# A change to a kernel

A Trainium2 kernel in raw Bass. Each change is traced through the code before it is run; then its result is given, and at the end why.

## The inputs

From the reference program:

~~~python
kernel_name = 'mk_gnn_preln_d1_gnn_r64_1d5726'
~~~

The reference program's inputs, by name, type and shape:

~~~text
x: float32 [50000, 128]
src: int32 [25000]
dst: int32 [25000]
edge_attr_42: float32 [25000, 42]
edge_weight: float32 [25000]
node_vec: float32 [50000]
L0_gnn_w_rel1: float32 [10, 128, 128]
L0_gnn_root1: float32 [128, 128]
L0_gnn_b1: float32 [128]
L0_gnn_w_rel2: float32 [10, 128, 128]
L0_gnn_root2: float32 [128, 128]
L0_gnn_b2: float32 [128]
~~~

## The kernel

This version passes the check below. Parts that the changes do not touch are left out, as marked.

~~~python
import concourse.bass as bass
from concourse import mybir
from contextlib import ExitStack, nullcontext
F32, I32, U8 = mybir.dt.float32, mybir.dt.int32, mybir.dt.uint8
ALU, ACT, AX = mybir.AluOpType, mybir.ActivationFunctionType, mybir.AxisListType
P = 128
N, C, E, R = 50000, 128, 25000, 10
ATTR, REL0 = 42, 16
EPS = 1e-5
K = 8
HT = K // 2
HC = HT * C
GROUP = K * P
J = -(-E // P)
TAIL_P, TAIL_J = E // J, E % J
JH = J // 2
NG = -(-N // GROUP)
OVER = (NG * GROUP - N) // K
USED = (E + R * (P - 1)) // P
TILES = -(-USED // K) * K
EG = TILES // K
LAST = USED - (EG - 1) * K
SLOTS = TILES * P
HR = TILES // 2
SPARE = 2 * GROUP
KEY = 1 << 16
PADKEY = R * KEY
TROWS = -(-(SLOTS + 2) // P) * P
SKIP = 1 << 20
LATE = 3
assert J % 2 == 0 and JH < TAIL_J and (NG * GROUP - N) % K == 0 and NG % 4 == 1 and EG % 2 == 0 and 2 * (EG - 2) == NG - 1 and HR <= P
def wait(eng, sem, value):
    if not (isinstance(value, int) and value <= 0):
        eng.wait_ge(sem, value)
def alone(eng, ticks):
    eng.sem_inc(ticks, 1)
class Own:
    def __init__(self, eng, sem):
        self.eng, self.sem, self.base, self.n = eng, sem, 0, 0
    def done(self, ins):
        ins.then_inc(self.sem, 1)
        self.n += 1
        self.eng.wait_ge(self.sem, self.base + self.n)
    def mark(self, ins):
        ins.then_inc(self.sem, 1)
        self.n += 1
        return self.n
    def until(self, n):
        self.eng.wait_ge(self.sem, self.base + n)
    def enter(self, i, per):
        self.start = self.base + self.n if self.n or isinstance(self.base, int) else self.start
        self.base, self.per, self.n = self.start + i * per, per, 0
    def leave(self, times):
        assert self.n == self.per, (self.n, self.per)
        self.base, self.n = self.start + times * self.per, 0
def build(nc, x, src, dst, attr, w_rel1, root1, b1, w_rel2, root2, b2, out):
    ctx = ExitStack()
    with ctx:
        def sb(name, shape, dt=F32):
            return ctx.enter_context(nc.sbuf_tensor(name, shape, dt))
        def sem(name):
            return ctx.enter_context(nc.semaphore(name))
        def dram(name, shape, dt=F32):
            return nc.dram_tensor(name, shape, dt, kind="Internal").ap()
# ... lines 65 to 72 left out
        msg2 = sb("msg2", [P, TILES, C])
        scratch = msg2[:, :, :].rearrange("p t c -> p (t c)")
        at = [0]
        def carve(n, dt=F32):
            at[0] += n
            assert at[0] <= TILES * C
            v = scratch[:, at[0] - n:at[0]]
            return v if dt is F32 else v.bitcast(dt)
# ... lines 81 to 95 left out
        def halves(dt=F32):
            return carve(2 * P, dt).rearrange("p (h i) -> p h i", h=2)
# ... lines 98 to 107 left out
        rel_c, power, flag = carve(TILES), carve(TILES), carve(TILES)
        flag_f, packed, packed_f = carve(EG), carve(TILES), carve(TILES // HT)
        shift4, full, full_f, full_n = carve(TILES), carve(LAST), carve(1), carve(1)
        rec_first = carve(2 * K * 2).rearrange("p (k c) -> p k c", c=2)
# ... lines 112 to 114 left out
        high_i, high, open_end, meet = carve(K, I32), carve(K), carve(K), carve(1)
        top = carve(1)
        below, over = (carve(2 * K * K).rearrange("p (t u) -> p t u", t=K) for _ in range(2))
        same_b = carve(2 * P // 4, U8).rearrange("p (h i) -> p h i", h=2)
        src_all, aim_all = sb("src_all", [P, TILES + 2 * K], I32), sb("aim_all", [P, TILES], I32)
        rc_all = sb("rc_all", [P, TILES])
        rels = sb("rels", [1, TILES // HT], I32)
        starts = sb("starts", [1, EG + 3], I32)
        mask = sb("mask", [P, EG, GROUP], U8)
        g_idx, s_idx = sb("g_idx", [P, 2, K], I32), sb("s_idx", [P, 2, K], I32)
        eg, eh = sb("eg", [P, 2, K, C]), sb("eh", [P, 2, K, C])
        ehT = eh[:, :, :, :].rearrange("p a k c -> p a (k c)")
        sums = sb("sums", [P, 2, GROUP])
        msg = sb("msg", [P, 2, K, C])
        dx = sb("dx", [P, K, C])[:, :, :]
        x_ring = [dx, msg[:, 0], eg[:, 0], eg[:, 1]]
        dh = sb("dh", [P, 2, K, C])
        dT = sb("dT", [P, 2, GROUP])
        do = sb("do", [P, 2, K, C])
        d_st = e_st = sb("d_st", [P, K, 6])
        d_mv, e_mv = sb("d_mv", [P, 2, K, 2]), sb("e_mv", [P, 2, K, 2])
        d_neg, d_sd, d_rs = sb("d_neg", [P, 2, K]), sb("d_sd", [P, 2, K]), sb("d_rs", [P, 2, K])
        e_neg, e_sd, e_rs = sb("e_neg", [P, 2, K]), sb("e_sd", [P, 2, K]), sb("e_rs", [P, 2, K])
        ps = [ctx.enter_context(nc.psum_tensor(f"bank{n}", [P, HC], F32)) for n in range(8)]
        Td, Te, Md, Me = ps[0:2], ps[2:4], ps[4:6], ps[6:8]
        S = {}
        for name in ("rec_out attr_in attr_in2 ids_in consts_in made pads_set filled spare_zero rec_ready offs sorted "
                     "last_in p1_done cur_in m_in keys_in tops_t tops_in tops_b src_T metaT mask_out meta x_kept d2_x "
                     "d1_mean d1_std d1_relu d1_T d1_hT d1_M d1_evac "
                     "next e1_mean e1_std e1_par e1_relu e1_T e1_scan e1_M e1_evac "
                     "d2_T d2_hT d2_M d2_evac e2_relu e2_T e2_scan e2_M e2_evac staged "
                     "dve_own pool_own dve_ticks pool_ticks").split():
            S[name] = sem(name)
        S["d1_in"] = [sem(f"d1_in{n}") for n in range(4)]
        for name in "d1_stored e1_in mask_in e1_add d2_p d2_stored e2_in e2_add".split():
            S[name] = [sem(f"{name}{n}") for n in range(2)]
        block = ctx.enter_context(nc.Block())
        def rows(a, g):
            base = g * GROUP if not isinstance(g, int) else min(g * GROUP, N - GROUP)
            return a[bass.ds(base, GROUP), :].rearrange("(p k) c -> p (k c)", k=K)
        def flat(t, par):
            return t[:, par, :, :].rearrange("p k c -> p (k c)")
        def kept(j):
            return msg2[:, bass.ds(j * K, K), :]
        def shifted(by):
            return [table[by + h * HR * P:by + (h + 1) * HR * P, :].rearrange("(t i) c -> t (i c)", i=P)
                    for h in range(2)]
        @block.sync
        def _(sp):
            whole = TAIL_P // 16 * 16
            def load_edges(a, t, j0, j1, done):
                v = a[0:TAIL_P * J].rearrange("(p j) a -> p j a", j=J)[:, j0:j1].rearrange("p j a -> p (j a)")
                for p in (slice(0, whole), slice(whole, TAIL_P)):
                    sp.dma_start(t[p, j0:j1].rearrange("p j a -> p (j a)"), v[p]).then_inc(S[done], 16)
                tail = a[TAIL_P * J + j0:min(TAIL_P * J + j1, E)].rearrange("(p j) a -> p (j a)", p=1)
                sp.dma_start(t[TAIL_P:TAIL_P + 1, j0:min(j1, TAIL_J)].rearrange("p j a -> p (j a)"),
                             tail).then_inc(S[done], 16)
# ... lines 172 to 175 left out
            load_edges(dst, dst_i0.unsqueeze(2), 0, J, "ids_in")
            sp.wait_ge(S["pads_set"], 3)
            sp.dma_start(table.rearrange("(p j) c -> p (j c)", p=P),
                         fill.rearrange("p j c -> p (j c)")).then_inc(S["filled"], 16)
            for t in (pre1, out):
                sp.dma_start(t[N:N + SPARE, :].rearrange("(p k) c -> p (k c)", p=P),
                             zeros).then_inc(S["spare_zero"], 16)
            for t, a in ((w1, w_rel1), (w2, w_rel2)):
                sp.dma_start(t.rearrange("c (r o) -> c r o", r=R),
                             a.rearrange("r c o -> c r o")).then_inc(S["consts_in"], 16)
            for t, a in ((r1, root1), (r2, root2), (b1c, b1.unsqueeze(1)),
                         (b2b, b2.partition_broadcast(P))):
                sp.dma_start(t[:, :], a).then_inc(S["consts_in"], 16)
            def load1(g, q):
                wait(sp, S["d1_relu"], 2 * g - 6)
                sp.dma_start(x_ring[q].rearrange("p k c -> p (k c)"), rows(x, g)).then_inc(S["d1_in"][q], 16)
            def own_rows(g):
                return slice(OVER if isinstance(g, int) and g == NG - 1 else 0, P)
            def store1(g, par):
                sp.wait_ge(S["d1_evac"], 2 * g + 2)
                sp.dma_start(rows(pre1, g)[own_rows(g)],
                             flat(do, par)[own_rows(g)]).then_inc(S["d1_stored"][par], 16)
            def quad1(i, more=4):
                for q in range(4):
                    if q < more:
                        load1(4 * i + 4 + q, q)
                    store1(4 * i + q, q % 2)
            for q in range(4):
                load1(q, q)
            quad1(0)
            with sp.Fori(1, NG // 4 - 1) as i:
                quad1(i)
            quad1(NG // 4 - 1, more=1)
            store1(NG - 1, 0)
            sp.wait_ge(S["rec_out"], 16 * J)
            for t, by in ((cur, 1), (prev, 0), (nxt, 2)):
                for h, v in enumerate(shifted(by)):
                    sp.dma_start(t[0:HR, h].rearrange("p i c -> p (i c)"), v).then_inc(S["cur_in" if by == 1 else "m_in"], 16)
            tile_recs = table[1:1 + SLOTS, :].rearrange("(t i) c -> t i c", i=P)
            for t, i, before in ((rec_first[0:EG, K:2 * K], 0, 0), (rec_first[1:EG, 0:K], 0, 1),
                                 (rec_last[0:EG], P - 1, 0)):
                v = tile_recs[0:(EG - before) * K, i, :].rearrange("(e k) c -> e k c", k=K)
                sp.dma_start(t, v).then_inc(S["keys_in"], 16)
            sp.wait_ge(S["meta"], 1)
            for h in range(2):
                sp.dma_start(mask_d[h * HR:(h + 1) * HR, :], same_b[0:HR, h, :]).then_inc(S["mask_out"], 16)
            sp.wait_ge(S["mask_out"], 32)
            def masks1(i):
                for par in range(2):
                    e = 2 * i + par
                    wait(sp, S["e1_scan"], 2 * e - 2)
                    v = mask_d[bass.ds(e * K, K), :].rearrange("t i -> (t i)").partition_broadcast(P)
                    sp.dma_start(mask[:, bass.ds(e, 1), :].rearrange("p e i -> p (e i)"),
                                 v).then_inc(S["mask_in"][par], 16)
            def load_x(j):
                sp.dma_start(dx.rearrange("p k c -> p (k c)"), rows(x, 2 * j)).then_inc(S["d2_x"], 16)
            def keep_x(j, g):
                sp.dma_start(kept(j).rearrange("p k c -> p (k c)"), rows(x, g)).then_inc(S["x_kept"], 16)
            masks1(0)
            sp.wait_ge(S["meta"], 3)
            sp.wait_ge(S["spare_zero"], 32)
            with sp.Fori(1, EG // 2) as i:
                masks1(i)
                keep_x(2 * i - 2, 4 * i - 3)
                keep_x(2 * i - 1, 4 * i - 1)
            keep_x(EG - 1, NG - 1)
            load_x(0)
            sp.wait_ge(S["p1_done"], 1)
            def load_p(g, par):
                wait(sp, S["d2_T"], 2 * g - 2)
                sp.dma_start(flat(dh, par), rows(pre1, g)).then_inc(S["d2_p"][par], 16)
            def store2(g, par):
                sp.wait_ge(S["d2_evac"], 2 * g + 2)
                sp.dma_start(rows(out, g)[own_rows(g)],
                             flat(do, par)[own_rows(g)]).then_inc(S["d2_stored"][par], 16)
            def step2(j, more=True):
                load_p(2 * j + 2, 0)
                store2(2 * j, 0)
                if more:
                    load_x(j + 1)
                if more:
                    load_p(2 * j + 3, 1)
                store2(2 * j + 1, 1)
            for par in range(2):
                load_p(par, par)
            step2(0)
            with sp.Fori(1, EG - 3) as j:
                step2(j)
            step2(EG - 3, more=False)
            store2(NG - 1, 0)
            sp.wait_ge(S["d2_stored"][1], 16 * (NG // 2))
            sp.wait_ge(S["d2_stored"][0], 16 * (NG // 2 + 1))
        @block.gpsimd
        def _(pool):
            own = Own(pool, S["pool_own"])
            pool.memset(ident[:, :], 0.0)
            own.done(pool.memset(ones, 1.0))
            pool.affine_select(out=ident[:, :], in_=ident[:, :], compare_op=ALU.not_equal, fill=1.0,
                               base=0, pattern=[[-1, P]], channel_multiplier=1)
            pool.affine_select(out=tri, in_=ones, compare_op=ALU.is_gt, fill=0.0,
                               base=0, pattern=[[1, P]], channel_multiplier=-1)
            pool.iota(e_no, pattern=[[1, J]], base=0, channel_multiplier=J,
                      allow_small_or_imprecise_dtypes=True)
            pool.iota(r_no, pattern=[[1, R]], base=0, channel_multiplier=0,
                      allow_small_or_imprecise_dtypes=True)
            pool.iota(s_no[0:HR], pattern=[[HR * P, 2], [1, P]], base=0, channel_multiplier=P,
                      allow_small_or_imprecise_dtypes=True)
            pool.iota(s_i[0:HR], pattern=[[HR * P, 2], [1, P]], base=0,
                      channel_multiplier=P).then_inc(S["made"], 1)
            pool.wait_ge(S["filled"], 16)
            for h in range(2):
                pool.wait_ge(S["sorted"], h + 1)
                for j in range(h * JH, (h + 1) * JH):
                    pool.indirect_dma_start(
                        table, bass.IndirectOffsetOnAxis(ap=row_i[:, j:j + 1], axis=0), rec[:, j, :], None,
                        bounds_check=TROWS - 1, oob_is_err=False).then_inc(S["rec_out"], 16)
            def last_tiles():
                return pool.value_load(starts[0:1, EG:EG + 1], min_val=0, max_val=(1 << LAST) - 1)
            def group(e):
                return pool.If(last_tiles()) if isinstance(e, int) and e == EG - 1 else nullcontext()
            def each_tile(e, do):
                if not isinstance(e, int) or e < EG - 1:
                    for k in range(K):
                        do(k)
                    return
                full = last_tiles()
                for k in range(LAST):
                    with pool.If(full & (1 << k)):
                        do(k)
            def all_in(done, said=None):
                tiles = pool.value_load(starts[0:1, EG + 1:EG + 2], min_val=0, max_val=LAST)
                pool.wait_ge(done[1], tiles * 16 + 16 * K * (EG // 2 - 1))
                alone(pool, said or S["pool_ticks"])
            def gather(table_, e, i, par, before, done):
                def fetch(k):
                    pool.indirect_dma_start(
                        eg[:, par, k, :], None, table_,
                        bass.IndirectOffsetOnAxis(ap=g_idx[:, par, k:k + 1], axis=0)
                    ).then_inc(S[done][par], 16)
                with group(e):
                    pool.wait_ge(S["next"], e + before + 1)
                    alone(pool, S["pool_ticks"])
                    each_tile(e, fetch)
            def scatter_add(table_, e, i, par, done, ready, count):
                def add(k):
                    pool.indirect_dma_start(
                        table_, bass.IndirectOffsetOnAxis(ap=s_idx[:, par, k:k + 1], axis=0),
                        msg[:, par, k, :], None, compute_op=ALU.add).then_inc(S[done][par], 16)
                def all_earlier(k):
                    wait(pool, S[done][par], 16 * (K * i + k))
                    wait(pool, S[done][1 - par], 16 * K * (i + par))
                    alone(pool, S["pool_ticks"])
                def add_after(k):
                    with pool.If(bits & (1 << k)):
                        all_earlier(k)
                    add(k)
                with group(e):
# ... lines 333 to 337 left out
                    with pool.Else():
                        each_tile(e, add)
            def pair1(i, more=True):
                for par in range(2):
                    if more:
                        gather(x, 2 * i + par + 2, i, par, 0, "e1_in")
                    if isinstance(i, int) and i == 0 and par == 0:
                        pool.wait_ge(S["meta"], 2)
                        pool.wait_ge(S["spare_zero"], 32)
                        pool.wait_ge(S["d1_stored"][0], 16 * (NG // 2 + 1))
                        pool.wait_ge(S["d1_stored"][1], 16 * (NG // 2))
                    e = 2 * i + par
                    scatter_add(pre1, e, i, par, "e1_add", "e1_evac", 2 * e + 2)
# ... lines 351 to 358 left out
            pair1(EG // 2 - 1, more=False)
            pool.wait_ge(S["e1_add"][0], 16 * K * EG // 2)
            all_in(S["e1_add"], S["p1_done"])
            def gathers2(i):
                for par in range(2):
                    gather(pre1, 2 * i + par, i, par, EG, "e2_in")
# ... lines 365 to 369 left out
            def stored2(groups):
                pool.wait_ge(S["d2_stored"][0], 16 * ((groups + 1) // 2))
                pool.wait_ge(S["d2_stored"][1], 16 * (groups // 2))
                alone(pool, S["pool_ticks"])
            def adds2(i):
                for par in range(2):
                    e = 2 * i + par
                    scatter_add(out, e, i, par, "e2_add", "staged", e + 1)
                    if isinstance(e, int) and e == 0:
                        stored2(NG)
# ... lines 380 to 385 left out
            adds2(EG // 2 - 1)
            pool.wait_ge(S["e2_add"][0], 16 * K * EG // 2)
            all_in(S["e2_add"])
        @block.vector
        def _(dve):
            own = Own(dve, S["dve_own"])
            V = nc.vector
# ... lines 393 to 432 left out
            own.done(V.tensor_tensor_scan(n_sum, ones[:, 0:R], n_f, 0.0, ALU.mult, ALU.add))
            own.done(V.tensor_tensor(n_sum, n_sum, n_f, ALU.subtract))
            own.done(V.scalar_tensor_tensor(shift, n_sum, float(P), both[:, 0:R], ALU.mult, ALU.add))
            for h in range(2):
# ... lines 437 to 439 left out
                                                 ALU.add, ALU.mult)
                own.done(one)
                own.done(V.tensor_reduce(row_f[:, j], rank[:, :, j].rearrange("p r j -> p j r"), axis=AX.X,
                                         op=ALU.add))
                own.done(V.scalar_tensor_tensor(row_f[:, j], void[:, j], float(SKIP), row_f[:, j],
                                                ALU.mult, ALU.add))
                V.tensor_copy(row_i[:, j], row_f[:, j]).then_inc(S["sorted"], 1)
            def stats(t, st):
                for k in range(K):
                    ins = V.bn_stats(st[:, k, :], t[:, k, :])
                return ins
            def moments(st, mv):
                for k in range(K):
                    ins = V.bn_aggr(mv[:, k, :], st[:, k, :])
                return ins
            def negate1(g, par):
                wait(dve, S["d1_relu"], 2 * g - 2)
                V.tensor_scalar(d_neg[:, par, :], d_mv[:, par, :, 0], -1.0, None,
                                ALU.mult).then_inc(S["d1_mean"], 1)
            def back1(g, par, h):
                dve.wait_ge(S["d1_M"], 2 * g + h + 1)
                rs = d_rs[:, par, HT * h:HT * h + HT].unsqueeze(2).to_broadcast([P, HT, C])
                V.tensor_tensor(do[:, par, HT * h:HT * h + HT, :], Md[h][:, :].rearrange("p (k c) -> p k c", c=C),
                                rs, ALU.mult).then_inc(S["d1_evac"], 1)
            def step1(i, q, ahead=2):
                g, par, q2 = 4 * i + q, q % 2, (q + 2) % 4
                if ahead == 2:
                    dve.wait_ge(S["d1_in"][q2], 16 * (i + 1 + (q + 2) // 4))
                    seen = own.mark(stats(x_ring[q2], d_st))
                if ahead:
                    dve.wait_ge(S["d1_std"], g + 2)
                    wait(dve, S["d1_evac"], 2 * g)
                    scaled = own.mark(V.reciprocal(d_rs[:, 1 - par, :], d_sd[:, 1 - par, :]))
                if ahead == 2:
                    own.until(seen)
                    alone(dve, S["dve_ticks"])
                    seen = own.mark(moments(d_st, d_mv[:, par]))
                wait(dve, S["d1_stored"][par], 16 * (2 * i + q // 2))
                back1(g, par, 0)
                if ahead == 2:
                    own.until(seen)
                    negate1(g + 2, par)
                back1(g, par, 1)
            for g in range(2):
                dve.wait_ge(S["d1_in"][g], 16)
                own.done(stats(x_ring[g], d_st))
                own.done(moments(d_st, d_mv[:, g]))
                negate1(g, g)
            dve.wait_ge(S["d1_std"], 1)
            own.done(V.reciprocal(d_rs[:, 0, :], d_sd[:, 0, :]))
            for q in range(4):
                step1(0, q)
            with dve.Fori(1, NG // 4 - 1) as i:
                own.enter(i - 1, 12)
                for q in range(4):
                    step1(i, q)
            own.leave(NG // 4 - 2)
            for q in range(4):
                step1(NG // 4 - 1, q, ahead=2 if q < 3 else 1)
            step1(NG // 4, 0, ahead=0)
            def first_indices():
                for par in range(2):
                    V.tensor_copy(g_idx[:, par, :], src_all[:, par * K:par * K + K]).then_inc(S["next"], 1)
            def measure(e, i, par):
                if isinstance(e, int) and e == EG - 1:
                    dve.wait_ge(S["last_in"], 1)
                else:
                    dve.wait_ge(S["e1_in"][par], 16 * K * (i + 1))
                wait(dve, S["e1_relu"], 2 * e - 2)
                own.done(stats(eg[:, par], e_st))
                alone(dve, S["dve_ticks"])
                moments(e_st, e_mv[:, par]).then_inc(S["e1_mean"], 1)
            def scales(e, par):
                dve.wait_ge(S["e1_std"], e + 1)
                own.done(V.reciprocal(e_rs[:, par, :], e_sd[:, par, :]))
                V.scalar_tensor_tensor(e_neg[:, par, :], e_mv[:, par, :, 0], -1.0, e_rs[:, par, :],
                                       ALU.mult, ALU.mult).then_inc(S["e1_par"], 1)
            V.memset(key_first[0:1, 0:K], float(15 * KEY))
            V.memset(flag[0:1, 0:1], 0.0)
            for k in range(K):
                V.memset(power[0:1].rearrange("p (g k) -> p g k", k=K)[:, :, k], float(1 << k))
                V.memset(shift4[0:1].rearrange("p (g k) -> p g k", k=K)[:, :, k], float(16 ** (k % HT)))
            dve.wait_ge(S["src_T"], 1)
            own.done(V.tensor_copy(src_all[:, 0:TILES], Md[0][:, 0:TILES]))
            first_indices()
            V.tensor_copy(src_all[:, TILES:], src_all[:, 0:2 * K])
            dve.wait_ge(S["cur_in"], 32)
            dve.wait_ge(S["m_in"], 64)
            key = cur[0:HR, :, :, 1]
            r = slice(0, HR)
# ... lines 530 to 533 left out
            own.done(V.tensor_scalar(node_i[r], s_i[r], SPARE - 1, None, ALU.bitwise_and))
            V.tensor_copy(same_b[r], same[r]).then_inc(S["meta"], 1)
            V.tensor_tensor(last[r], last[r], first[r], ALU.mult)
            V.tensor_copy(spare[r], node_i[r])
# ... lines 538 to 544 left out
            g = slice(0, EG)
            dve.wait_ge(S["keys_in"], 48)
            V.tensor_copy(low_i[g], key_first[g])
            V.tensor_scalar(open_end[g], key_last[g], float(PADKEY), None, ALU.is_equal)
# ... lines 549 to 567 left out
            for h in range(2):
                ins = V.tensor_tensor_scan(begun[r, h], first[r, h], first[r, h], 0.0, ALU.max, ALU.max)
            ins.then_inc(S["tops_in"], 1)
            own.done(V.tensor_tensor(node[r], node[r], spare[r], ALU.subtract))
            own.done(V.tensor_tensor(node[r], node[r], last[r], ALU.mult))
            own.done(V.tensor_tensor(aim[r], node[r], spare[r], ALU.add))
            V.memset(tops[0:1, 0:1], 0.0)
            dve.wait_ge(S["tops_t"], 1)
            V.tensor_copy(tops[0:1, 1:TILES + 1], Td[0][0:1, 0:TILES])
            V.tensor_scalar(full[0:1], Td[1][0:1, (EG - 1) * K:USED], float(R), None, ALU.is_lt)
            own.done(V.tensor_scalar(rel_c[0:1], Td[1][0:1, 0:TILES], float(R - 1), None, ALU.min))
            V.tensor_tensor_scan(top_sum[0:1], tops[0:1], tops[0:1], 0.0, ALU.max,
                                 ALU.max).then_inc(S["tops_in"], 1)
            V.tensor_reduce(full_n[0:1], full[0:1], axis=AX.X, op=ALU.add)
            own.done(V.tensor_tensor(flag[0:1, 1:TILES], rel_c[0:1, 1:TILES], rel_c[0:1, 0:TILES - 1],
# ... lines 583 to 597 left out
            measure(0, 0, 0)
            dve.wait_ge(S["tops_b"], 1)
            own.done(V.tensor_copy(carry[r], Te[0][r, 0:2]))
            own.done(V.tensor_tensor(begun[r], begun[r], carry[r].unsqueeze(2).to_broadcast([HR, 2, P]), ALU.max))
            V.scalar_tensor_tensor(count[r], s_no[r], 1.0, begun[r], ALU.add, ALU.subtract).then_inc(S["tops_in"], 1)
            scales(0, 0)
            dve.wait_ge(S["metaT"], 1)
            V.tensor_copy(aim_all[:, :], Td[0][:, 0:TILES]).then_inc(S["meta"], 1)
            V.reciprocal(rc_all[:, :], Te[1][:, 0:TILES]).then_inc(S["meta"], 1)
            def scan(e, i, par, L):
                marks = mask[:, bass.ds(e, 1), :].rearrange("p e i -> p (e i)")
                for h in range(2):
                    dve.wait_ge(S["e1_T" if L == "e1" else "e2_relu"], 2 * e + h + 1)
                    rows_T = Te[h][:, :] if L == "e1" else ehT[:, par, h * HC:(h + 1) * HC]
                    if L == "e1":
                        dve.wait_ge(S["mask_in"][par], 16 * (i + 1))
                    wait(dve, S[L + "_M"], 2 * e + h - 3)
                    wait(dve, S[L + "_scan"], 2 * e + h)
                    before = sums[:, par, HC - 1:HC] if h else sums[:, 1 - par, GROUP - 1:GROUP]
                    if h == 0 and isinstance(e, int) and e == 0:
                        before = 0.0
                    V.tensor_tensor_scan(sums[:, par, h * HC:(h + 1) * HC], marks[:, h * HC:(h + 1) * HC],
                                         rows_T, before, ALU.mult, ALU.add).then_inc(S[L + "_scan"], 1)
                V.tensor_copy(g_idx[:, par, :], src_all[:, bass.ds(K * e + 2 * K, K)]).then_inc(S["next"], 1)
            def over_count(e, h, to, L):
                dve.wait_ge(S[L + "_M"], 2 * e + h + 1)
                rc = rc_all[:, bass.ds(K * e + HT * h, HT)].unsqueeze(2).to_broadcast([P, HT, C])
                V.tensor_tensor(to, Me[h][:, :].rearrange("p (k c) -> p k c", c=C), rc,
                                ALU.mult).then_inc(S[L + "_evac"], 1)
            def edges1(i):
                for par in range(2):
                    e = 2 * i + par
                    if not isinstance(e, int) or e > 0:
                        measure(e, i, par)
                        scales(e, par)
                    scan(e, i, par, "e1")
                    wait(dve, S["e1_add"][par], 16 * K * i)
                    V.tensor_copy(s_idx[:, par, :], aim_all[:, bass.ds(K * e, K)])
                    for h in range(2):
                        over_count(e, h, msg[:, par, HT * h:HT * h + HT, :], "e1")
            edges1(0)
            with dve.Fori(1, EG // 2 - 1) as i:
                own.enter(i - 1, 4)
                edges1(i)
            own.leave(EG // 2 - 2)
            edges1(EG // 2 - 1)
            def residual(j, x_in, par):
                wait(dve, S["d2_stored"][par], 16 * j)
                own.done(V.tensor_tensor(do[:, par, :, :], x_in,
                                         b2b[:, :].unsqueeze(1).to_broadcast([P, K, C]), ALU.add))
            def back2(g, par):
                for h in range(2):
                    dve.wait_ge(S["d2_M"], 2 * g + h + 1)
                    o = flat(do, par)[:, h * HC:(h + 1) * HC]
                    V.tensor_tensor(o, Md[h][:, :], o, ALU.add).then_inc(S["d2_evac"], 1)
            def edge_out(e):
                for h in range(2):
                    over_count(e, h, msg2[:, bass.ds(K * e + HT * h, HT), :], "e2")
            def step2(j, i, epar):
                dve.wait_ge(S["d2_x"], 16 * (j + 1))
                residual(j, dx, 0)
                scan(j, i, epar, "e2")
                back2(2 * j, 0)
                residual(j, kept(j), 1)
                edge_out(j)
                back2(2 * j + 1, 1)
            def stage(i):
                for par in range(2):
                    wait(dve, S["e2_add"][par], 16 * K * i)
                    V.tensor_copy(s_idx[:, par, :], aim_all[:, bass.ds((2 * i + par) * K, K)])
                    V.tensor_copy(msg[:, par, :, :], msg2[:, bass.ds((2 * i + par) * K, K), :]).then_inc(S["staged"], 1)
            dve.wait_ge(S["x_kept"], 16 * (NG // 2 + 1))
            step2(0, 0, 0)
            step2(1, 0, 1)
            dve.wait_ge(S["p1_done"], 1)
            dve.wait_ge(S["e2_evac"], 4)
            stage(0)
            with dve.Fori(1, (EG - 2) // 2) as i:
                own.enter(i - 1, 4)
                step2(2 * i, i, 0)
                step2(2 * i + 1, i, 1)
            own.leave((EG - 2) // 2 - 1)
            residual(NG // 2, kept(EG - 1), 0)
            back2(NG - 1, 0)
            scan(EG - 2, EG // 2 - 1, 0, "e2")
            edge_out(EG - 2)
            scan(EG - 1, EG // 2 - 1, 1, "e2")
            edge_out(EG - 1)
            dve.wait_ge(S["e2_evac"], 2 * EG)
            with dve.Fori(1, EG // 2) as i:
                stage(i)
        @block.scalar
        def _(act):
            A = nc.scalar
            def deviations(g, par):
                act.wait_ge(S["d1_mean"], g + 1)
                A.activation(d_sd[:, par, :], d_mv[:, par, :, 1], ACT.Sqrt, bias=eps[:, :]).then_inc(S["d1_std"], 1)
                wait(act, S["d1_T"], 2 * g - 2)
            def centred(g, par, q, h):
                for k in range(HT * h, HT * h + HT):
                    ins = A.activation(dh[:, par, k, :], x_ring[q][:, k, :], ACT.Relu, bias=d_neg[:, par, k:k + 1])
                ins.then_inc(S["d1_relu"], 1)
            def back(L, g, par):
                for h in range(2):
                    act.wait_ge(S[L + "_T"], 2 * g + h + 1)
                    wait(act, S[L + "_M"], 2 * g + h - 3)
                    to = dT[:, par, h * HC:(h + 1) * HC]
                    if L == "d1":
                        ins = A.activation(to, Td[h][:, :], ACT.Copy)
                    else:
                        ins = A.activation(to, Td[h][:, :], ACT.Relu, bias=b1c[:, :])
                    ins.then_inc(S[L + "_hT"], 1)
            def quad1(i):
                for q in range(4):
                    g, par, q1 = 4 * i + q, q % 2, (q + 1) % 4
                    deviations(g + 1, 1 - par)
                    centred(g + 1, 1 - par, q1, 0)
                    back("d1", g, par)
                    centred(g + 1, 1 - par, q1, 1)
            deviations(0, 0)
            centred(0, 0, 0, 0)
            centred(0, 0, 0, 1)
            quad1(0)
            with act.Fori(1, NG // 4) as i:
                quad1(i)
            back("d1", NG - 1, 0)
            def edges1(i):
                for par in range(2):
                    e = 2 * i + par
                    act.wait_ge(S["e1_mean"], e + 1)
                    A.activation(e_sd[:, par, :], e_mv[:, par, :, 1], ACT.Sqrt, bias=eps[:, :]).then_inc(S["e1_std"], 1)
                    act.wait_ge(S["e1_par"], e + 1)
                    wait(act, S["e1_T"], 2 * e - 2)
                    for h in range(2):
                        for k in range(HT * h, HT * h + HT):
                            ins = A.activation(eh[:, par, k, :], eg[:, par, k, :], ACT.Relu,
                                               bias=e_neg[:, par, k:k + 1], scale=e_rs[:, par, k:k + 1])
                        ins.then_inc(S["e1_relu"], 1)
            edges1(0)
            with act.Fori(1, EG // 2) as i:
                edges1(i)
            def edge2(e, par):
                for h in range(2):
                    act.wait_ge(S["e2_T"], 2 * e + h + 1)
                    wait(act, S["e2_scan"], 2 * e + h - 3)
                    A.activation(ehT[:, par, h * HC:(h + 1) * HC], Te[h][:, :], ACT.Relu,
                                 bias=b1c[:, :]).then_inc(S["e2_relu"], 1)
            def step2(j, epar):
                edge2(j, epar)
                back("d2", 2 * j + 1, 1)
                back("d2", 2 * j + 2, 0)
            act.wait_ge(S["d1_M"], 2 * NG)
            act.wait_ge(S["e1_T"], 2 * EG)
            back("d2", 0, 0)
            step2(0, 0)
            step2(1, 1)
            with act.Fori(1, (EG - 2) // 2) as i:
                step2(2 * i, 0)
                step2(2 * i + 1, 1)
            edge2(EG - 2, 0)
            edge2(EG - 1, 1)
        @block.tensor
        def _(pe):
            T = nc.tensor
            def turn(t, par, h, bank):
                for k in range(HT):
                    ins = T.transpose(bank[:, k * P:(k + 1) * P], t[:, par, HT * h + k, :], ident[:, :])
                return ins
            def dense_T(L, g, par, i):
                for h in range(2):
                    if L == "d1":
                        pe.wait_ge(S["d1_relu"], 2 * g + h + 1)
                    else:
                        pe.wait_ge(S["d2_p"][par], 16 * (i + 1))
                    wait(pe, S[L + "_hT"], 2 * g + h - 1)
                    turn(dh, par, h, Td[h]).then_inc(S[L + "_T"], 1)
            def dense_M(L, g, par, root):
                for h in range(2):
                    pe.wait_ge(S[L + "_hT"], 2 * g + h + 1)
                    wait(pe, S[L + "_evac"], 2 * g + h - 1)
                    for k in range(HT):
                        ins = T.matmul(Md[h][:, k * C:(k + 1) * C], dT[:, par, (HT * h + k) * P:(HT * h + k + 1) * P],
                                       root[:, :], start=True, stop=True)
                    ins.then_inc(S[L + "_M"], 1)
            def edge_T(L, e, par, i):
                for h in range(2):
                    if L == "e1":
                        pe.wait_ge(S["e1_relu"], 2 * e + h + 1)
                        wait(pe, S["e1_scan"], 2 * e + h - 1)
                        turn(eh, par, h, Te[h]).then_inc(S["e1_T"], 1)
                    else:
                        if isinstance(e, int) and e == EG - 1:
                            pe.wait_ge(S["last_in"], 2)
                        else:
                            pe.wait_ge(S["e2_in"][par], 16 * K * (i + 1))
                        wait(pe, S["e2_relu"], 2 * e + h - 1)
                        turn(eg, par, h, Te[h]).then_inc(S["e2_T"], 1)
            def edge_rels(e):
                return [pe.value_load(rels[0:1, bass.ds(2 * e + h, 1)], min_val=0, max_val=16 ** HT - 1)
                        for h in range(2)]
            def edge_M(L, e, par, w, rel):
                for h in range(2):
                    pe.wait_ge(S[L + "_scan"], 2 * e + h + 1)
                    wait(pe, S[L + "_evac"], 2 * e + h - 1)
                    for k in range(HT):
                        col = ((rel[h] >> (4 * k)) & 15) * C + w
                        ins = T.matmul(Me[h][:, k * C:(k + 1) * C], sums[:, par, (HT * h + k) * P:(HT * h + k + 1) * P],
                                       w_all[:, bass.ds(col, C)], start=True, stop=True)
                    ins.then_inc(S[L + "_M"], 1)
            pe.wait_ge(S["made"], 1)
            pe.wait_ge(S["rec_ready"], 1)
            T.matmul(Me[0][:, 0:R], tri, n_f, start=True, stop=True)
            T.matmul(Me[0][:, R:2 * R], ones, n_f, start=True, stop=True).then_inc(S["offs"], 1)
            pe.wait_ge(S["consts_in"], 96)
            def pair1(i):
                dense_M("d1", 2 * i, 0, r1)
                dense_T("d1", 2 * i + 1, 1, i)
                dense_M("d1", 2 * i + 1, 1, r1)
                dense_T("d1", 2 * i + 2, 0, i)
# ... lines 817 to 820 left out
            dense_M("d1", NG - 1, 0, r1)
            pe.wait_ge(S["d1_evac"], 2 * NG)
            pe.wait_ge(S["cur_in"], 32)
            for h in range(2):
                ins = T.transpose(Md[0][:, h * HR:(h + 1) * HR], cur[0:HR, h, :, 0], ident[0:HR, 0:HR])
            ins.then_inc(S["src_T"], 1)
            pe.wait_ge(S["d1_hT"], 2 * NG)
            pe.wait_ge(S["tops_in"], 1)
            for h in range(2):
                T.transpose(Td[0][0:1, h * HR:(h + 1) * HR], begun[0:HR, h, P - 1:P], ident[0:HR, 0:HR])
            for h in range(2):
                T.transpose(Td[1][0:1, h * HR:(h + 1) * HR], rel_rf[0:HR, h:h + 1], ident[0:HR, 0:HR])
            ins = T.transpose(Td[1][0:1, TILES:TILES + EG], meet[0:EG], ident[0:EG, 0:EG])
            ins.then_inc(S["tops_t"], 1)
            pe.wait_ge(S["tops_in"], 2)
            for h in range(2):
                ins = T.transpose(Te[0][0:HR, h:h + 1], top_sum[0:1, h * HR:(h + 1) * HR], ident[0:1, 0:1])
            ins.then_inc(S["tops_b"], 1)
            pe.wait_ge(S["tops_in"], 3)
            for h in range(2):
                for bank, a in ((Td[0], aim[0:HR, h, :]), (Te[1], count[0:HR, h, :])):
                    ins = T.transpose(bank[:, h * HR:(h + 1) * HR], a, ident[0:HR, 0:HR])
            ins.then_inc(S["metaT"], 1)
            pe.wait_ge(S["meta"], 3)
            def edges1(i):
                for par in range(2):
                    rel = edge_rels(2 * i + par)
                    edge_T("e1", 2 * i + par, par, i)
                    edge_M("e1", 2 * i + par, par, 0, rel)
            edges1(0)
            with pe.Fori(1, EG // 2) as i:
                edges1(i)
            def step2(j, i, epar):
                rel = edge_rels(j)
                edge_T("e2", j, epar, i)
                dense_M("d2", 2 * j, 0, r2)
                dense_T("d2", 2 * j + 1, 1, j)
                edge_M("e2", j, epar, R * C, rel)
                dense_M("d2", 2 * j + 1, 1, r2)
                dense_T("d2", 2 * j + 2, 0, j + 1)
# ... lines 861 to 871 left out
_NAMES = {"x": "x", "src": "src", "dst": "dst", "attr": "edge_attr_42",
          "w_rel1": "L0_gnn_w_rel1", "root1": "L0_gnn_root1", "b1": "L0_gnn_b1",
          "w_rel2": "L0_gnn_w_rel2", "root2": "L0_gnn_root2", "b2": "L0_gnn_b2"}
def kernel(**inputs):
# ... lines 876 to 880 left out
    for short, name in _NAMES.items():
# ... lines 882 to 885 left out
        args.append(nc.dram_tensor(f"in_{short}", a.shape, mybir.dt.from_np(a.dtype), kind="ExternalInput").ap())
    args.append(nc.dram_tensor("out_rows", (N + SPARE, C), F32, kind="ExternalOutput").ap())
# ... lines 888 to 891 left out
~~~

## The check

Each version is built for the chip and then run in the instruction-level simulator with its race detector on. The run must end, and the outputs must be finite and agree with the reference within bounds. A version can fail by a data race, a semaphore race, a deadlock, NaN or inf, wrong values, a read of memory that it has not written, or a refusal by the build. The simulator fills memory that was never written with NaN and refuses most reads of bytes that still belong to an earlier tile.

## Change 1, to the kernel above

~~~diff
--- before.py
+++ after.py
@@ -127,6 +127,7 @@
         sums = sb("sums", [P, 2, GROUP])
         msg = sb("msg", [P, 2, K, C])
         dx = sb("dx", [P, K, C])[:, :, :]
+        x_even = [dx, msg[:, 1]]
         x_ring = [dx, msg[:, 0], eg[:, 0], eg[:, 1]]
         dh = sb("dh", [P, 2, K, C])
         dT = sb("dT", [P, 2, GROUP])
@@ -139,14 +140,14 @@
         Td, Te, Md, Me = ps[0:2], ps[2:4], ps[4:6], ps[6:8]
         S = {}
         for name in ("rec_out attr_in attr_in2 ids_in consts_in made pads_set filled spare_zero rec_ready offs sorted "
-                     "last_in p1_done cur_in m_in keys_in tops_t tops_in tops_b src_T metaT mask_out meta x_kept d2_x "
-                     "d1_mean d1_std d1_relu d1_T d1_hT d1_M d1_evac "
+                     "last_in p1_done cur_in m_in keys_in tops_t tops_in tops_b src_T metaT mask_out meta x_kept "
+                     "d1_mean d1_std d1_relu d1_last d1_T d1_hT d1_M d1_evac "
                      "next e1_mean e1_std e1_par e1_relu e1_T e1_scan e1_M e1_evac "
                      "d2_T d2_hT d2_M d2_evac e2_relu e2_T e2_scan e2_M e2_evac staged "
                      "dve_own pool_own dve_ticks pool_ticks").split():
             S[name] = sem(name)
         S["d1_in"] = [sem(f"d1_in{n}") for n in range(4)]
-        for name in "d1_stored e1_in mask_in e1_add d2_p d2_stored e2_in e2_add".split():
+        for name in "d1_stored e1_in mask_in e1_add d2_p d2_x d2_stored e2_in e2_add".split():
             S[name] = [sem(f"{name}{n}") for n in range(2)]
         block = ctx.enter_context(nc.Block())
         def rows(a, g):
@@ -188,6 +189,7 @@
                 sp.dma_start(t[:, :], a).then_inc(S["consts_in"], 16)
             def load1(g, q):
                 wait(sp, S["d1_relu"], 2 * g - 6)
+                wait(sp, S["d1_last"], g - 3)
                 sp.dma_start(x_ring[q].rearrange("p k c -> p (k c)"), rows(x, g)).then_inc(S["d1_in"][q], 16)
             def own_rows(g):
                 return slice(OVER if isinstance(g, int) and g == NG - 1 else 0, P)
@@ -227,8 +229,9 @@
                     v = mask_d[bass.ds(e * K, K), :].rearrange("t i -> (t i)").partition_broadcast(P)
                     sp.dma_start(mask[:, bass.ds(e, 1), :].rearrange("p e i -> p (e i)"),
                                  v).then_inc(S["mask_in"][par], 16)
-            def load_x(j):
-                sp.dma_start(dx.rearrange("p k c -> p (k c)"), rows(x, 2 * j)).then_inc(S["d2_x"], 16)
+            def load_x(j, epar):
+                sp.dma_start(x_even[epar].rearrange("p k c -> p (k c)"),
+                             rows(x, 2 * j)).then_inc(S["d2_x"][epar], 16)
             def keep_x(j, g):
                 sp.dma_start(kept(j).rearrange("p k c -> p (k c)"), rows(x, g)).then_inc(S["x_kept"], 16)
             masks1(0)
@@ -239,7 +242,7 @@
                 keep_x(2 * i - 2, 4 * i - 3)
                 keep_x(2 * i - 1, 4 * i - 1)
             keep_x(EG - 1, NG - 1)
-            load_x(0)
+            load_x(0, 0)
             sp.wait_ge(S["p1_done"], 1)
             def load_p(g, par):
                 wait(sp, S["d2_T"], 2 * g - 2)
@@ -248,20 +251,24 @@
                 sp.wait_ge(S["d2_evac"], 2 * g + 2)
                 sp.dma_start(rows(out, g)[own_rows(g)],
                              flat(do, par)[own_rows(g)]).then_inc(S["d2_stored"][par], 16)
-            def step2(j, more=True):
+            def step2(j, epar, more_p=True, more_x=True):
                 load_p(2 * j + 2, 0)
                 store2(2 * j, 0)
-                if more:
-                    load_x(j + 1)
-                if more:
+                if more_x:
+                    load_x(j + 2, epar)
+                if more_p:
                     load_p(2 * j + 3, 1)
                 store2(2 * j + 1, 1)
             for par in range(2):
                 load_p(par, par)
-            step2(0)
-            with sp.Fori(1, EG - 3) as j:
-                step2(j)
-            step2(EG - 3, more=False)
+            load_x(1, 1)
+            step2(0, 0)
+            step2(1, 1)
+            with sp.Fori(1, (EG - 2) // 2 - 1) as i:
+                step2(2 * i, 0)
+                step2(2 * i + 1, 1)
+            step2(EG - 4, 0, more_x=False)
+            step2(EG - 3, 1, more_x=False, more_p=False)
             store2(NG - 1, 0)
             sp.wait_ge(S["d2_stored"][1], 16 * (NG // 2))
             sp.wait_ge(S["d2_stored"][0], 16 * (NG // 2 + 1))
@@ -452,6 +459,10 @@
                 for k in range(K):
                     ins = V.bn_aggr(mv[:, k, :], st[:, k, :])
                 return ins
+            def centred(g, par, q):
+                wait(dve, S["d1_T"], 2 * g - 2)
+                V.tensor_scalar(dh[:, par, K - 1, :], x_ring[q][:, K - 1, :], d_mv[:, par, K - 1, 0:1], 0.0,
+                                ALU.subtract, ALU.max).then_inc(S["d1_last"], 1)
             def negate1(g, par):
                 wait(dve, S["d1_relu"], 2 * g - 2)
                 V.tensor_scalar(d_neg[:, par, :], d_mv[:, par, :, 0], -1.0, None,
@@ -479,12 +490,14 @@
                 if ahead == 2:
                     own.until(seen)
                     negate1(g + 2, par)
+                    centred(g + 2, par, q2)
                 back1(g, par, 1)
             for g in range(2):
                 dve.wait_ge(S["d1_in"][g], 16)
                 own.done(stats(x_ring[g], d_st))
                 own.done(moments(d_st, d_mv[:, g]))
                 negate1(g, g)
+                centred(g, g, g)
             dve.wait_ge(S["d1_std"], 1)
             own.done(V.reciprocal(d_rs[:, 0, :], d_sd[:, 0, :]))
             for q in range(4):
@@ -654,24 +667,23 @@
                 for h in range(2):
                     over_count(e, h, msg2[:, bass.ds(K * e + HT * h, HT), :], "e2")
             def step2(j, i, epar):
-                dve.wait_ge(S["d2_x"], 16 * (j + 1))
-                residual(j, dx, 0)
+                dve.wait_ge(S["d2_x"][epar], 16 * (i + 1))
+                residual(j, x_even[epar], 0)
                 scan(j, i, epar, "e2")
                 back2(2 * j, 0)
                 residual(j, kept(j), 1)
                 edge_out(j)
                 back2(2 * j + 1, 1)
-            def stage(i):
-                for par in range(2):
-                    wait(dve, S["e2_add"][par], 16 * K * i)
-                    V.tensor_copy(s_idx[:, par, :], aim_all[:, bass.ds((2 * i + par) * K, K)])
-                    V.tensor_copy(msg[:, par, :, :], msg2[:, bass.ds((2 * i + par) * K, K), :]).then_inc(S["staged"], 1)
+            def stage(e, i, par):
+                wait(dve, S["e2_add"][par], 16 * K * i)
+                V.tensor_copy(s_idx[:, par, :], aim_all[:, bass.ds(e * K, K)])
+                V.tensor_copy(msg[:, par, :, :], msg2[:, bass.ds(e * K, K), :]).then_inc(S["staged"], 1)
             dve.wait_ge(S["x_kept"], 16 * (NG // 2 + 1))
             step2(0, 0, 0)
             step2(1, 0, 1)
             dve.wait_ge(S["p1_done"], 1)
             dve.wait_ge(S["e2_evac"], 4)
-            stage(0)
+            stage(0, 0, 0)
             with dve.Fori(1, (EG - 2) // 2) as i:
                 own.enter(i - 1, 4)
                 step2(2 * i, i, 0)
@@ -679,13 +691,15 @@
             own.leave((EG - 2) // 2 - 1)
             residual(NG // 2, kept(EG - 1), 0)
             back2(NG - 1, 0)
+            stage(1, 0, 1)
             scan(EG - 2, EG // 2 - 1, 0, "e2")
             edge_out(EG - 2)
             scan(EG - 1, EG // 2 - 1, 1, "e2")
             edge_out(EG - 1)
             dve.wait_ge(S["e2_evac"], 2 * EG)
             with dve.Fori(1, EG // 2) as i:
-                stage(i)
+                for par in range(2):
+                    stage(2 * i + par, i, par)
         @block.scalar
         def _(act):
             A = nc.scalar
@@ -694,7 +708,7 @@
                 A.activation(d_sd[:, par, :], d_mv[:, par, :, 1], ACT.Sqrt, bias=eps[:, :]).then_inc(S["d1_std"], 1)
                 wait(act, S["d1_T"], 2 * g - 2)
             def centred(g, par, q, h):
-                for k in range(HT * h, HT * h + HT):
+                for k in range(HT * h, HT * h + HT - h):
                     ins = A.activation(dh[:, par, k, :], x_ring[q][:, k, :], ACT.Relu, bias=d_neg[:, par, k:k + 1])
                 ins.then_inc(S["d1_relu"], 1)
             def back(L, g, par):
@@ -767,6 +781,8 @@
                 for h in range(2):
                     if L == "d1":
                         pe.wait_ge(S["d1_relu"], 2 * g + h + 1)
+                        if h:
+                            pe.wait_ge(S["d1_last"], g + 1)
                     else:
                         pe.wait_ge(S["d2_p"][par], 16 * (i + 1))
                     wait(pe, S[L + "_hT"], 2 * g + h - 1)
~~~

### Trace

1. Hunks in order.
 - `x_even = [dx, msg[:, 1]]`: a second landing buffer for layer 2's x rows.
 - Semaphores: `d1_last` is new; `d2_x` becomes a pair.
 - `load1` gains a wait on `d1_last`, `g - 3`.
 - `load_x(j, epar)` writes `x_even[epar]` and increments `d2_x[epar]`.
 - SP `step2` loads x two steps ahead; `load_x(1, 1)` follows `p1_done`; the loop is unrolled by two.
 - DVE `centred` writes `dh[:, par, 7, :]`, called in `step1` and the prologue.
 - DVE `step2` reads `x_even[epar]`; `stage` is split per group, with `stage(1, 0, 1)` placed after `back2(NG - 1, 0)`.
 - ACT `centred` drops k=7; PE `dense_T` waits `d1_last` for h=1.

2. Constants: NG=49, USED=26270//128=205, TILES=208, EG=26, LAST=5, JH=98. The last edge group is e=25 (parity 1), covering tiles 200..204.

3. New DVE operand. `d_mv[:, par, K - 1, 0:1]` is a [P,1] fp32 scalar in SBUF, and 0.0 is an immediate; the ops are subtract, then max. This equals Relu(x - mean), which ACT computed. The Trainium skill (VectorE) warns that a statistic used as a scalar by a following op is stale without a semaphore. `own.until(seen)` after `moments`, and `own.done(moments(...))` in the prologue, supply it. Legal and fresh.

4. Is `dh` complete and unshared? ACT h=0 covers k=0..3; h=1 has range(4, 7), so k=4..6; DVE covers k=7. PE reads k=7 only in h=1, after `d1_last >= g + 1`. For g=0 that is 1, from the prologue's first call; for g=1, 2. Overwriting waits `d1_T >= 2g - 2`: g=2 needs 2, so both transposes of group 0. At g=48 it needs 94, so group 46 is finished. Complete.

5. Could `centred` stall DVE? At step g it waits `d1_T >= 2g + 2`, after `back1(g, par, 0)` saw `d1_M >= 2g + 1`. PE issues T(g) both halves before M(g), and matmuls complete in program order, so the value is present. PE's T(g,1) needs the call made in step g-2. PE reaches T(g) after M(g-1,1), which needs `d1_evac >= 2g - 2`, and that evacuation follows the call. No cycle. `own.enter(i - 1, 12)` also holds, since `centred` increments only `d1_last`: three marks per step, four steps.

6. Ring reuse. `load1(g)` needs group g-4 finished: ACT gives 2(g-4)+2 = 2g-6, DVE gives (g-4)+1 = g-3. For g=4 these are 2 and 1; for g=48 they are 90 and 45. DVE calls: two in the prologue, then steps 0..46, making 49. Group 48 uses `dx`; its later overwrite by `load_x(0, 0)` follows `store1(NG - 1, 0)`, which waits for evacuations after that read. Sound.

7. Layer 2 x counts. SP steps are 0, 1, then i=1..10 giving j=2..21, then 22 and 23. Loads are x(0), x(1), then j+2 for j=0..21, ending at x(23). Each parity gets 12 loads; DVE waits up to 16*12. `load_p` still ends at 48 (step 23) and includes 47 (step 22). `load_x(j + 2, epar)` follows `store2(2 * j, 0)`, whose `d2_evac >= 4j + 2` follows the completed `residual(j, ...)`. For j=1 and x(3) into `msg[:, 1]` that is 6. No overwrite of an unread x, and no shared increment between two loads in flight.

8. Staging. `stage(1, 0, 1)` overwrites `msg[:, 1]` after `residual(23, ...)` used `own.done`, and x(23) had landed by the `d2_x[1]` wait. `msg2` rows of e=1 are complete by `e2_evac >= 4`. `staged` goes 1 after e=0, 2 after e=1, then e=2..25 in order. Pool's e=0 asks for 1. `stored2(NG)` needs back2(48), which comes before the new stage on DVE. The e=1 scatter asks for 2, reached after that. No stall on the printed lines.

9. Who last used `msg[:, 1]` before `load_x(1, 1)`? In layer 1 DVE writes it for odd e through `over_count(e, h, msg[:, par, ...], "e1")`, the last time at e=25, and pool's scatter reads it. SP's only new gate is `sp.wait_ge(S["p1_done"], 1)`. Does `p1_done` cover both?

10. Readers: `all_in` waits `e1_add[1] >= tiles * 16 + 16 * K * 12`, so every issued scatter is complete. Covered.

11. Writer at e=25. Pool orders itself after it only by scatter_add's `e1_evac` count 2*25+2 = 52. The body, printed or left out, sits under `with group(e):`, and for e=25 `group` is `pool.If(last_tiles())`. Part of scatter_add and pair1 is left out, so the exact line is unseen, but the ready wait's place is after that `with`. If the mask is zero, pool skips it. Then `p1_done` needs `e1_add[0] >= 16*8*13` (e=24 done, behind `e1_evac >= 50`) and `e1_add[1] >= 16*8*12` (e=23 done). Neither mentions DVE's e=25.

12. DVE still executes e=25 unconditionally: `edges1(EG // 2 - 1)` measures, scans and writes both halves of `msg[:, 1]`, raising `e1_evac` to 51 and 52. Has SP another edge to these writes? `masks1` at e=25 asks `e1_scan >= 48`, reached by e=23. `load_p(0)` and `load_p(1)` have non-positive `d2_T` waits. `keep_x` and `load_x(0, 0)` add none. So on an empty last group the DMA into `msg[:, 1]` is unordered with DVE's two writes. Formerly the DMA went to `dx`, which phase e1 never touches.

13. Is the last group empty on the drawn input? It holds tiles 200 upward. The tile total is the sum over ten relations of ceil(n_r/128): at least 196, at most 205. With relations drawn about evenly, the mean is 195.3 + 10*0.496, about 200.3, with a spread near 0.9. A total of 200 or less is somewhat more likely than not. The drawn data are not printed, so this remains a likelihood. With 201 or more, pool enters the group and waits for 52, which closes the question.

14. Space: no new tensor is allocated; `d1_last` and the second `d2_x` bring the semaphores to 76, below the 256 on the core, of which some are reserved.

15. Weighing: the moved k=7 work, ring waits, x counts and staging all close. The one open place is `load_x(1, 1)` into `msg[:, 1]` against DVE's e=25 `over_count`, ordered only when the last edge group holds a tile. The forecast is a data race on that buffer, conditional on an empty last group; otherwise the version should pass.

Verdict before the run: it fails with a data race (chance of passing: 42 in 100).

### Result

The version failed with a data race.

~~~text
RaceCondition: Single-core race (core 0)
WRITE(msg) without proper synchronization with prior op WRITE(msg) which is DVE instruction #1815, but this WRITE is only synchronized with DVE instructions through #1792. The current op is SDMA packets on HWDGE queue of SP (qSPDynamicHW) engines 0,1,2,3,4,5,6,7,8,9,10,11,12,13,14,15 (#184 on engine 0).
Prior Instruction I-5036 : DVE TensorTensor wait:S[e1_M]>=51 out=[dt.float32@msg_set+1024:[[2048, 128], [1, 512]]] in=[dt.float32@bank6_set:[[512, 128], [1, 512]], dt.float32@rc_all_set+200:[[208, 128], [1, 4], [0, 128]]] op=AluOpType.mult  update:S[e1_evac]++1
Current Instruction I-337 :  SP DMACopy out=[dt.float32@msg_set+1024:[[2048, 128], [1, 1024]]] in=[dt.float32@in_x_set+262144:[[1024, 128], [1, 1024]]] queue=qSPDynamicHW mode=Copy oob_is_err=True cce_op=AluOpType.bypass single_packet=False ant_dge_precooked=True  update:S[d2_x1]+=16
~~~

## Trying a fix

Steps 9 to 12 found it: SP instruction I-337, `load_x(1, 1)` incrementing `d2_x1`, meets DVE I-5036, the group 25 write behind `e1_M` >= 51. The repair must make SP wait for `e1_evac` 52, whether or not pool enters its last group.

~~~diff
--- before.py
+++ after.py
@@ -262,4 +262,5 @@
             for par in range(2):
                 load_p(par, par)
+            sp.wait_ge(S["e1_evac"], 2 * EG)
             load_x(1, 1)
             step2(0, 0)
~~~

DVE raises `e1_evac` to 52 after both writes of group 25, unconditionally, so SP's DMA follows them even when pool skips the group. No deadlock is expected: the masks are already issued, and phase e1 needs nothing that SP does later. Later x loads follow this one in SP order. The residual risk is a second race hidden in the split staging or left-out pool lines, though the printed counts close. Chance of passing: 88 in 100.

The patched version passed the check.

The run confirms that no race remains between the x load and DVE's group 25 writes; it does not show whether pool's last group was empty, and the patched version was not run on a chip. The patch cures the fault. It gives up only the overlap of `load_x(1, 1)`, and of the SP work behind it, with those evacuations when pool skips the group. Both first `load_p` calls still come before the new wait.

## Why change 1 failed

The deciding rule, from the message and the code, is that two writes of the same bytes need an ordering edge, and a gate that reaches the writer only through its reader gives none on a trip where that reader is skipped. Before the change the buffer itself protected these lines: the DMA wrote only `dx`. On a chip a late DVE write could replace landed x rows and spoil the residual; the Trainium skill's architecture page calls unsynced access a real hazard.

The trace in hindsight. The forecast was right. Steps 11 and 12 decided it. The result settles the doubt left in steps 13 and 15 as far as the race goes: in this run no edge reached the e=25 write, as an empty last group would give. The patched version passed, and no second fault showed.

Step 14 is false: "bring the semaphores to 76". The printed names give 56 single, 4 for `d1_in` and 9 pairs, so 78, still below the 256 on the core, of which some are reserved.

Step 11 rested partly on left-out `scatter_add` lines, and step 13 was an estimate, since the drawn edges are not printed.

To carry over. When a prefetch is redirected into a buffer an earlier phase used, check its gate against that buffer's last writer as well as its last reader, including trips where the reader is skipped under an `If` but the writer still runs.
